# A change to a kernel

A Trainium2 kernel in raw Bass. Each change is traced through the code before it is run; then its result is given, and at the end why.

## The inputs

From the reference program:

~~~python
kernel_name = 'mk_perceiver_d1_seqx_r8_0c5f5b'
~~~

The reference program's inputs, by name, type and shape:

~~~text
x: float32 [4, 32, 256]
ctx_512: float32 [4, 512, 64]
L0_xattn_Wq: float32 [256, 256]
L0_xattn_Wkv_expand: float32 [512, 64]
L0_xattn_Wout: float32 [256, 256]
L0_attn_Wq: float32 [256, 256]
L0_attn_bq: float32 [256]
L0_attn_Bq: float32 [16, 256]
L0_attn_Aq: float32 [256, 16]
L0_attn_Wk: float32 [256, 256]
L0_attn_bk: float32 [256]
L0_attn_Bk: float32 [16, 256]
L0_attn_Ak: float32 [256, 16]
L0_attn_Wv: float32 [256, 256]
L0_attn_bv: float32 [256]
L0_attn_Bv: float32 [16, 256]
L0_attn_Av: float32 [256, 16]
L0_attn_Wo: float32 [256, 256]
L0_attn_bo: float32 [256]
L0_attn_Bo: float32 [16, 256]
L0_attn_Ao: float32 [256, 16]
L0_ffn_router_w: float32 [32, 256]
L0_ffn_expert_bias: float32 [32]
L0_ffn_gate_w: float32 [32, 128, 256]
L0_ffn_up_w: float32 [32, 128, 256]
L0_ffn_down_w: float32 [32, 256, 128]
L0_ffn_shared_gate_w: float32 [128, 256]
L0_ffn_shared_up_w: float32 [128, 256]
L0_ffn_shared_down_w: float32 [256, 128]
~~~

## The kernel

This version passes the check below. Parts that the changes do not touch are left out, as marked.

~~~python
from contextlib import ExitStack
import concourse.bass as bass
from concourse import mybir
F32 = mybir.dt.float32
BF16 = mybir.dt.bfloat16
F32R = mybir.dt.float32r
ALU = mybir.AluOpType
ACT = mybir.ActivationFunctionType
AX_X = mybir.AxisListType.X
B, S, D, L = 4, 32, 256, 64
T = B * S
DC = D // 128
NH, HD = 16, 16
G = 4
NG = NH // G
V1 = HD + 1
R = 16
LORA_SCALE = 8.0 / R
# ... lines 19 to 25 stand in the diff
PAIR = DC * GU + 2 * D
SLOTS = 8
RAW = 8
WHOLE = 4
# ... lines 30 to 37 stand in the diff
ROUTER = EBIAS + E
SMALL = ROUTER + DC * E
# ... lines 40 to 46 stand in the diff
        def pb(name):
            return ctx.enter_context(nc.psum_tensor(name, [128, 512], F32))
        def pb2(name):
# ... lines 50 to 56 stand in the diff
        xwq_sb = sb("xwq_sb", [128, DC, D])
        lora_sb = sb("lora_sb", [128, 2 * D])
        rows_sb = sb("rows_sb", [1, T + D])
        aw_sb = sb("aw_sb", [128, 4, DC * D])
        shared_sb = sb("shared_sb", [128, DC * 2 * I + D])
# ... lines 62 to 71 stand in the diff
        negident = small_sb[:, NEGIDENT:NEGIDENT + 128]
        minus_mean = sb("minus_mean", [128, 128])
        stats = sb("stats", [T, 3, 6])
        moments = sb("moments", [T, 3, 2])
        var_eps = sb("var_eps", [T, 3])
        rstd = sb("rstd", [T, 3])
        clip_at = sb("clip_at", [T, 2])
# ... lines 79 to 87 stand in the diff
        qT = sb("qT", [128, 2, DC, T])
        k_heads = sb("k_heads", [128, DC, G, T])
        v_heads = sb("v_heads", [128, B, NG, G, V1])
        row_max = sb("row_max", [T, 2, DC, 2, G])
        shifted = sb("shifted", [T, 2, 2 * G * S])
        probs = sb("probs", [T, 2, 2 * G * S])
        probsT = sb("probsT", [128, 2, 2, T])
# ... lines 95 to 97 left out
        warm_sb = sb("warm_sb", [128, 128], BF16)
# ... lines 99 to 117 left out
        gu_clip = sb("gu_clip", [T, 4, 2, 2, I])
        h = sb("h", [T, 2, 2, I])
        hT = sb("hT", [128, 2, 2, T])
        xnT_parts = sb("xnT_parts", [128, 2, DC, T], F32R)
        y_sb = sb("y_sb", [T, D])
# ... lines 123 to 135 stand in the diff
        powers_set = sem("powers_set")
        warm_set = sem("warm_set")
        xc_psum = sem("xc_psum")
        xc0_ready = sem("xc0_ready")
        xc1_ready = sem("xc1_ready")
        sq_ready = sem("sq_ready")
        minus_var_psum = sem("minus_var_psum")
# ... lines 143 to 152 stand in the diff
        q_psum = sem("q_psum")
        k_ready = sem("k_ready")
        v_act_ready = sem("v_act_ready")
        v_dve_ready = sem("v_dve_ready")
# ... lines 157 to 162 stand in the diff
        scores_ready = sem("scores_ready")
        max_ready = sem("max_ready")
        shift_ready = sem("shift_ready")
        exp_ready = sem("exp_ready")
        probsT_psum = sem("probsT_psum")
        probsT_act_ready = sem("probsT_act_ready")
        probsT_dve_ready = sem("probsT_dve_ready")
# ... lines 170 to 177 left out
        xf0_ready = sem("xf0_ready")
        xf1_ready = sem("xf1_ready")
# ... lines 180 to 196 left out
        gu_hi_ready = sem("gu_hi_ready")
        gu_lo_ready = [sem(f"gu_lo_ready{c}") for c in range(DC)]
        y_done = sem("y_done")
        fin = sem("fin")
        stored = sem("stored")
# ... lines 202 to 208 stand in the diff
            def load_gu(p):
                if p >= RAW + WHOLE:
                    sp.wait_ge(gu_ready, p - RAW - WHOLE + 2)
                elif p >= RAW:
                    for c in range(DC):
                        sp.wait_ge(gu_lo_ready[c], p - RAW + 1)
                sp.dma_start(gu_raw[:, raw_slot(p)], moe_w[:, p * PAIR:p * PAIR + DC * GU]).then_inc(ld_gu[p], 16)
            def load_dn(p):
                sp.dma_start(dn_w[:, p * 2 * D:(p + 1) * 2 * D], moe_w[:, p * PAIR + DC * GU:(p + 1) * PAIR]
# ... lines 218 to 222 left out
            sp.dma_start(shared_sb[:], shared_w).then_inc(ld["shared"], 16)
# ... lines 224 to 237 left out
        def _(pool):
            nc.gpsimd.memset(warm_sb[:], 1.0).then_inc(warm_set, 1)
            nc.gpsimd.memset(minus_mean[:], -1.0 / D).then_inc(powers_set, 1)
            nc.gpsimd.memset(inv_sqrt_power[:], -0.5).then_inc(powers_set, 1)
            nc.gpsimd.memset(ln_floor[:], 2.0 ** -64).then_inc(powers_set, 1)
            nc.gpsimd.memset(v_heads[:], 0.0).then_inc(zeroed, 1)
            nc.gpsimd.memset(key[:, E:E + K], SENTINEL).then_inc(zeroed, 1)
            nc.gpsimd.memset(score2[:, E:E + 1], 2e-20).then_inc(zeroed, 1)
            pool.wait_ge(zeroed, 3)
            for j in range(G):
                nc.gpsimd.memset(v_heads[j * S:(j + 1) * S, :, :, j, HD], 1.0).then_inc(zeroed, 1)
            pool.wait_ge(zeroed, 3 + G)
            pool.wait_ge(powers_set, 3)
# ... lines 251 to 258 stand in the diff
                cols = slice(c * GU, (c + 1) * GU)
                nc.gpsimd.tensor_tensor(gu_w[:, p % SLOTS, 1, cols], gu_raw[:, raw_slot(p), cols],
                                        gu_w[:, p % SLOTS, 0, cols], ALU.subtract).then_inc(gu_lo_ready[c], 1)
            for p in range(WHOLE, PAIRS):
                for c in range(DC):
                    if (p, c) == (WHOLE + 2, 0):
                        inverse_sqrt(2)
                        pool.wait_ge(gate_ready, 1)
                    gu_low(p, c)
# ... lines 268 to 297 stand in the diff
                    r = slice(64 * g, 64 * g + 64)
                    if a == 0:
                        nc.tensor.matmul(bP[c][:, g, 0:128], causal_sb[:, 0:128], causal_sb[:, 128:],
                                         start=True, stop=False, skip_group_check=True)
                for b in range(B):
                    for g in range(2):
                        r = slice(64 * g, 64 * g + 64)
                        nc.tensor.matmul(bP[c][b * S:(b + 1) * S, g, 0:G * S], qT[r, a, c, b * S:(b + 1) * S],
                                         k_heads[r, c, :, b * S:(b + 1) * S],
                                         start=(a == 1), stop=True, skip_group_check=True).then_inc(scores_ready, 1)
            def transpose_probs(a, c):
                pe.wait_ge(exp_ready, 2 * a + c + 1)
                for g in range(2):
                    last = nc.tensor.transpose(bP[c][:, 0, g * T:(g + 1) * T],
                                               probs[:, c, g * G * S:(g + 1) * G * S], ident)
                last.then_inc(probsT_psum, 1)
            def attend(a, c):
                for g in range(2):
                    for b in range(B):
                        last = nc.tensor.matmul(bP[c][b * S:(b + 1) * S, 1, g * G * V1:(g + 1) * G * V1],
                                                probsT[:, c, g, b * S:(b + 1) * S], v_heads[:, b, 2 * c + g],
                                                start=True, stop=True, skip_group_check=True)
                last.then_inc(pv_ready, 1)
            def transpose_heads(a, c):
                pe.wait_ge(heads_ready, 2 * a + c + 1)
                nc.tensor.transpose(bP[c][:, 0, 0:T], heads_out[:, a, c * 128:(c + 1) * 128], ident
                                    ).then_inc(headsT_psum, 1)
            def add_to_y(a, k, w):
                return nc.tensor.matmul(bY[:, 0:D], heads_outT[:, a, k, :], w[:, k, :],
                                        start=False, stop=(k == DC - 1), skip_group_check=True)
            def add_to_xt(a, k, w, c):
# ... lines 329 to 336 stand in the diff
                nc.tensor.matmul(bP[c][:, 1, 0:T], minus_mean[:], xT_sb[:, 1 - c, :], start=False, stop=True
                                 ).then_inc(xc_psum, 1)
            pe.wait_ge(ld["ctx"], 16)
# ... lines 340 to 389 stand in the diff
            pe.wait_ge(mean_ready, 1)
# ... lines 391 to 434 stand in the diff
            pe.wait_ge(headsT_ready, 3)
            for c in range(DC):
                add_to_xt(1, 0, woc, c)
            add_to_y(1, 0, aw[3])
            pe.wait_ge(headsT_ready, 4)
            for c in range(DC):
                add_to_xt(1, 1, woc, c).then_inc(xt_psum, 1)
            add_to_y(1, 1, aw[3]).then_inc(y_psum, 1)
            def gate_up_whole(n, k):
                return nc.tensor.matmul(bGU[n % 5][:, 0:GU], xfT[:, k, :], gu_raw[:, raw_slot(n - 1), k * GU:(k + 1) * GU],
                                        start=(k == 0), stop=(k == DC - 1))
            def gate_up(n):
                if n > 5:
                    pe.wait_ge(h_ready, n - 4)
                for k in range(DC):
                    if n <= WHOLE:
                        pe.wait_ge(ld_gu[n - 1], 16)
                        last = gate_up_whole(n, k)
                    else:
                        pe.wait_ge(gu_lo_ready[k], n - WHOLE)
                        for a, w in HI_LO:
                            last = nc.tensor.matmul(bGU[n % 5][:, 0:GU], xnT_parts[:, a, k, :],
                                                    gu_w[:, (n - 1) % SLOTS, w, k * GU:(k + 1) * GU],
                                                    start=(k == 0 and a == w == 0), stop=(k == DC - 1 and a == 1))
                last.then_inc(gu_ready, 1)
            def transpose_h(n, width=2):
                pe.wait_ge(h_ready, n + 1)
                for e in range(width):
                    last = nc.tensor.transpose(bHT[n % 2][:, e * T:(e + 1) * T], h[:, n % 2, e, :], ident)
                last.then_inc(hT_psum, 1)
            def down(n):
                pe.wait_ge(ld_dn[n - 1], 16)
                pe.wait_ge(hT_ready, n + 1)
                for e in range(2):
                    at = (n - 1) * 2 * D + e * D
                    last = nc.tensor.matmul(bY[:, 0:D], hT[:, n % 2, e, :], dn_w[:, at:at + D],
                                            start=False, stop=(n == PAIRS and e == 1), skip_group_check=True)
                last.then_inc(y_done, 1)
            pe.wait_ge(ld_gu[0], 16)
            pe.wait_ge(xf0_ready, 1)
            gate_up_whole(1, 0)
            pe.wait_ge(xf1_ready, 1)
            for k in range(DC):
                last = nc.tensor.matmul(bLogits[:, 0:E], xfT[:, k, :], small_sb[:, ROUTER + k * E:ROUTER + (k + 1) * E],
                                        start=(k == 0), stop=(k == DC - 1))
            last.then_inc(logits_ready, 1)
            gate_up_whole(1, 1).then_inc(gu_ready, 1)
            pe.wait_ge(ld["shared"], 16)
            for k in range(DC):
                last = nc.tensor.matmul(bShared[:, 0:2 * I], xfT[:, k, :], shared_sb[:, k * 2 * I:(k + 1) * 2 * I],
                                        start=(k == 0), stop=(k == DC - 1))
            last.then_inc(gu_ready, 1)
# ... lines 487 to 494 left out
            nc.tensor.matmul(bY[:, 0:D], hT[:, 0, 0, :], shared_sb[:, DC * 2 * I:], start=False, stop=False,
                             skip_group_check=True).then_inc(y_done, 1)
            for n in range(2, PAIRS + 1):
                if n + 4 <= PAIRS:
                    gate_up(n + 4)
                transpose_h(n)
                down(n - 1)
# ... lines 502 to 580 stand in the diff
            nc.scalar.activation(e_abs[:], abs_logits[:], ACT.Exp, scale=-1.0).then_inc(e_abs_ready, 1)
            act.wait_ge(e_abs_ready, 1)
            nc.scalar.activation(one_plus[:], e_abs[:], ACT.Identity, bias=1.0).then_inc(one_plus_ready, 1)
            act.wait_ge(one_plus_ready, 1)
# ... lines 585 to 587 left out
            nc.scalar.activation(ln_softplus[:], softplus[:], ACT.Ln, bias=ln_floor[:]
                                 ).then_inc(ln_softplus_ready, 1)
            act.wait_ge(half_power_ready, 1)
            nc.scalar.activation(root[:], half_power[:], ACT.Exp, scale=0.5).then_inc(root_ready, 1)
            nc.scalar.preload_act_table(ACT.Silu)
            def silu_unit(n):
                act.wait_ge(clip_ready, n + 1)
                width = 2 if n else 1
                bank = bGU[n % 5] if n else bShared
                dst = bank[:, 0:width * 2 * I].rearrange("p (e w i) -> p e w i", e=width, w=2)[:, :, 0, :]
                nc.scalar.activation(dst, gu_clip[:, n % 4, 0:width, 0, :], ACT.Silu, scale=rstd[:, 2:3]
                                     ).then_inc(silu_ready, 1)
            def hT_unit(n, width=2):
                act.wait_ge(hT_psum, n + 1)
                nc.scalar.activation(hT[:, n % 2, 0:width], bHT[n % 2][:, 0:width * T], ACT.Copy
# ... lines 603 to 615 left out
        def _(dve):
# ... lines 617 to 621 left out
            def mean_and_variance(n):
# ... lines 623 to 625 left out
                nc.vector.tensor_scalar(var_eps[:, n:n + 1], moments[:, n, 1:2], EPS, None, ALU.add
                                        ).then_inc(var_ready, 1)
            def spread_keys(a, c):
                dve.wait_ge(k_psum, DC * a + c + 1)
                src = bP[c][:, 0, 0:T].unsqueeze(1).to_broadcast([128, G, T])
                mask = hmask.unsqueeze(2).to_broadcast([128, G, T])
                if a == 0:
                    ins = nc.vector.tensor_tensor(k_heads[:, c], src, mask, ALU.mult)
                else:
                    ins = nc.vector.scalar_tensor_tensor(k_heads[:, c], src, small_sb[:, BIASK + c:BIASK + c + 1],
                                                         mask, ALU.add, ALU.mult)
                ins.then_inc(k_ready, 1)
            def shift_half(a, c):
                dve.wait_ge(scores_ready, 8 * (2 * a + c + 1))
                sc = bP[c][:, :, 0:G * S].rearrange("p g (j k) -> p g j k", k=S)
                nc.vector.tensor_reduce(row_max[:, a, c], sc, AX_X, ALU.max).then_inc(max_ready, 1)
                dve.wait_ge(max_ready, 2 * a + c + 1)
# ... lines 643 to 665 stand in the diff
                o = bP[c][:, 1, 0:2 * G * V1].rearrange("p (h d) -> p h d", h=2 * G)
                hs = slice(c * 2 * G, (c + 1) * 2 * G)
                nc.vector.reciprocal(inv_sum[:, a, hs], o[:, :, HD]).then_inc(inv_ready, 1)
                dve.wait_ge(inv_ready, 2 * a + c + 1)
                nc.vector.tensor_tensor(
                    heads_out[:, a, c * 128:(c + 1) * 128].rearrange("p (h d) -> p h d", d=HD), o[:, :, 0:HD],
# ... lines 672 to 724 stand in the diff
            dve.wait_ge(xf0_ready, 1)
            dve.wait_ge(xt_hi_ready, 1)
            nc.vector.tensor_tensor(xnT_parts[:, 1], xfT[:], xnT_parts[:, 0], ALU.subtract).then_inc(xt_lo_ready, 1)
            def clip(n):
                width = 2 if n else 1
                bank = bGU[n % 5] if n else bShared
                dve.wait_ge(gu_ready, max(2, n + 1))
                nc.vector.tensor_scalar(gu_clip[:, n % 4, 0:width], bank[:, 0:width * 2 * I],
# ... lines 733 to 739 stand in the diff
            dve.wait_ge(abs_ready, 1)
            step(nc.vector.tensor_scalar(logits_sb[:], bLogits[:, 0:E], rstd[:, 2:3], None, ALU.mult))
            dve.wait_ge(one_plus_ready, 1)
            step(nc.vector.tensor_scalar(den[:], one_plus[:], -1.0, TINY, ALU.add, ALU.add))
            step(nc.vector.reciprocal(den[:], den[:]))
            step(nc.vector.tensor_tensor(den[:], den[:], e_abs[:], ALU.mult))
            dve.wait_ge(ln_ready, 1)
            step(nc.vector.scalar_tensor_tensor(ratio[:], ln_one_plus[:], TINY, den[:], ALU.add, ALU.mult))
            nc.vector.scalar_tensor_tensor(softplus[:], logits_sb[:], 0.0, ratio[:], ALU.max, ALU.add
# ... lines 749 to 757 left out
            step(nc.vector.tensor_tensor(inv_root[:], inv_root[:], softplus[:], ALU.mult))
            dve.wait_ge(zeroed, 3)
            step(nc.vector.tensor_tensor(score2[:, 0:E], inv_root[:], root[:], ALU.add))
            step(nc.vector.scalar_tensor_tensor(key[:, 0:E], score2[:, 0:E], 0.5, small_sb[:, EBIAS:EBIAS + E],
                                                ALU.mult, ALU.add))
            step(nc.vector.max(top8[:], key[:]))
            step(nc.vector.match_replace(replaced[:], top8[:], key[:], -SENTINEL))
            step(nc.vector.scalar_tensor_tensor(weight[:], replaced[:, 0:E + 1], -SENTINEL, score2[:],
                                                ALU.is_equal, ALU.mult, accum_out=weight_sum[:, 0:1]))
            step(nc.vector.reciprocal(weight_sum[:, 1:2], weight_sum[:, 0:1]))
            nc.vector.tensor_scalar(gate[:], weight[:, 0:E], weight_sum[:, 1:2], rstd[:, 2:3], ALU.mult, ALU.mult
                                    ).then_inc(gate_ready, 1)
            def gate_h(n):
# ... lines 771 to 773 left out
                bank = bGU[n % 5] if n else bShared
                for e in range(2 if n else 1):
                    weight_e = gate[:, (n - 1) * 2 + e:(n - 1) * 2 + e + 1] if n else rstd[:, 2:3]
                    last = nc.vector.scalar_tensor_tensor(h[:, n % 2, e], gu_clip[:, n % 4, e, 1, :], weight_e,
                                                          bank[:, e * 2 * I:e * 2 * I + I], ALU.mult, ALU.mult)
                last.then_inc(h_ready, 1)
# ... lines 780 to 788 left out
            nc.vector.tensor_copy(y_sb[:], bY[:, 0:D]).then_inc(fin, 1)
def kernel(**inputs):
    import ml_dtypes
    import numpy as np
    import concourse.bacc as bacc
    from concourse.bass_utils import run_bass_kernel_spmd
    v = {n: np.asarray(a) for n, a in inputs.items()}
# ... lines 796 to 806 stand in the diff
    causal[:, 128:] = np.tile(np.where(hidden, -1e30, 0.0), (1, G))
    x_mask = np.concatenate([x, causal.astype(ml_dtypes.bfloat16).view(np.float32)], axis=1)
    small = np.zeros((128, SMALL), np.float32)
    small[:, XWO:XWO + DC * D] = chunked(v["L0_xattn_Wout"]).reshape(128, -1)
    small[:, NEGIDENT:NEGIDENT + 128] = -np.eye(128, dtype=np.float32)
    for at, name in ((BIASQ, "q"), (BIASK, "k"), (BIASV, "v"), (BIASO, "o")):
        small[:, at:at + DC] = v["L0_attn_b" + name].reshape(DC, 128).T
    small[:, EBIAS:EBIAS + E] = v["L0_ffn_expert_bias"][None, :]
    small[:, ROUTER:] = chunked(v["L0_ffn_router_w"]).reshape(128, DC * E)
    w_kv = v["L0_xattn_Wkv_expand"].T
    ctx = v["ctx_512"][:, :S].reshape(T, L).T
    ctx_kv = np.concatenate([np.concatenate([ctx, w_kv[:, :D]], axis=1), np.concatenate([ctx, w_kv[:, D:]], axis=1)])
    lora = np.zeros((4, 32, 2 * D), np.float32)
    for m, name in enumerate("kqvo"):
        lora[m, :R, :D] = v["L0_attn_B" + name]
        lora[m, :R, D:] = v["L0_attn_A" + name].T
    lora = lora.reshape(128, 2 * D)
    rows = np.concatenate([np.ones(T, np.float32), v["L0_attn_bo"]])[None, :]
    attn_w = np.stack([chunked(v["L0_attn_W" + m]).reshape(128, DC * D) for m in "kqvo"], axis=1)
    shared_gu = np.concatenate([chunked(v["L0_ffn_shared_gate_w"]), chunked(v["L0_ffn_shared_up_w"])], axis=2)
    shared = np.concatenate([shared_gu.reshape(128, -1), v["L0_ffn_shared_down_w"].T], axis=1)
    gu = np.stack([v["L0_ffn_gate_w"], v["L0_ffn_up_w"]], axis=1)
# ... lines 829 to 835 stand in the diff
    args = {n: nc.dram_tensor(n + "_dram", a.shape, mybir.dt.from_np(a.dtype), kind="ExternalInput").ap()
            for n, a in arrays.items()}
    out = nc.dram_tensor("out_dram", (T, D), F32, kind="ExternalOutput").ap()
    build(nc, out=out, **args)
    r = run_bass_kernel_spmd(nc, [{n + "_dram": a for n, a in arrays.items()}], core_ids=[0])
    return r.results[0]["out_dram"].reshape(B, S, D)
~~~

## The check

Each version is built for the chip and then run in the instruction-level simulator with its race detector on. The run must end, and the outputs must be finite and agree with the reference within bounds. A version can fail by a data race, a semaphore race, a deadlock, NaN or inf, wrong values, a read of memory that it has not written, or a refusal by the build. The simulator fills memory that was never written with NaN and refuses most reads of bytes that still belong to an earlier tile.

## Change 1, to the kernel above

~~~diff
--- before.py
+++ after.py
@@ -19,7 +19,7 @@
 SM_SCALE = HD ** -0.5
 E, I, K = 32, 128, 4
 CLIP = 7.0
-WARM = dict(start=6, keys=1)
+WARM = 6
 EPS = 1e-5
 PAIRS = E // 2
 GU = 4 * I
@@ -30,8 +30,8 @@
 HI_LO = ((0, 0), (0, 1), (1, 0))
 SENTINEL = 3e38
 TINY = 1e-30
-XT, IDENT, CENTRE, HMASK = 0, DC * T, DC * T + 128, DC * T + 256
-HEAD = HMASK + G
+IDENT, CENTRE, HMASK = 0, 128, 256
+CONSTS = HMASK + G
 XWO, NEGIDENT = 0, DC * D
 BIASQ = NEGIDENT + 128
 BIASK, BIASV, BIASO, EBIAS = BIASQ + 2, BIASQ + 4, BIASQ + 6, BIASQ + 8
@@ -40,7 +40,7 @@
 ONES, BO = 0, T
 def raw_slot(p):
     return p if p < RAW else (p - WHOLE) % RAW
-def build(nc, head, x_mask, small, ctx_kv, x_wq, lora, rows, attn_w, shared_w, moe_w, out):
+def build(nc, x_t, consts, x_mask, small, ctx_kv, x_wq, lora, rows, attn_w, shared_w, moe_w, out):
     with ExitStack() as ctx:
         def sb(name, shape, dt=F32):
             return ctx.enter_context(nc.sbuf_tensor(name, shape, dt))
@@ -50,7 +50,8 @@
             return ctx.enter_context(nc.psum_tensor(name, [128, 2, 512], F32))
         def sem(name):
             return ctx.enter_context(nc.semaphore(name))
-        head_sb = sb("head_sb", [128, HEAD])
+        xT_sb = sb("xT_sb", [128, DC, T])
+        consts_sb = sb("consts_sb", [128, CONSTS])
         x_mask_sb = sb("x_mask_sb", [T, D + 128])
         small_sb = sb("small_sb", [128, SMALL])
         ctx_sb = sb("ctx_sb", [2 * L, T + D])
@@ -62,10 +63,9 @@
         gu_raw = sb("gu_raw", [128, RAW, DC * GU])
         gu_w = sb("gu_w", [128, SLOTS, 2, DC * GU], F32R)
         dn_w = sb("dn_w", [128, PAIRS * 2 * D])
-        xT_sb = head_sb[:, XT:XT + DC * T].rearrange("p (c t) -> p c t", c=DC)
-        ident = head_sb[:, IDENT:IDENT + 128]
-        centre = head_sb[:, CENTRE:CENTRE + 128]
-        hmask = head_sb[:, HMASK:HMASK + G]
+        ident = consts_sb[:, IDENT:IDENT + 128]
+        centre = consts_sb[:, CENTRE:CENTRE + 128]
+        hmask = consts_sb[:, HMASK:HMASK + G]
         x_sb = x_mask_sb[:, 0:D]
         causal_sb = x_mask_sb[:, D:].bitcast(BF16)
         xwo = small_sb[:, XWO:XWO + DC * D].rearrange("p (c n) -> p c n", c=DC)
@@ -79,9 +79,12 @@
         inv_sqrt_power = sb("inv_sqrt_power", [T, 1])
         ln_floor = sb("ln_floor", [T, 1])
         xsq = sb("xsq", [128, DC, T])
-        xcT = sb("xcT", [128, 2, DC, T])
+        xcT = sb("xcT", [128, DC, T])
+        xcT2 = sb("xcT2", [128, DC, T])
         xnT = sb("xnT", [128, DC, T])
         xfT = sb("xfT", [128, DC, T])
+        lora_q = sb("lora_q", [128, DC, D])
+        bo_centred = sb("bo_centred", [128, DC])
         wo_sum = sb("wo_sum", [128, DC])
         wo_mean = sb("wo_mean", [128, DC])
         woc = sb("woc", [128, DC, D])
@@ -123,13 +126,13 @@
         bE, bXT0, bXT1, bY = (pb(n) for n in ("bE", "bXT0", "bXT1", "bY"))
         bP = (pb2("bP0"), pb2("bP1"))
         bXT = (bXT0, bXT1)
-        bLora = ((bXT0[:, T:T + D], bXT1[:, T:T + D]), (bE[:, 0:D], bE[:, D:]), (bP[0][:, 1, 0:D], bE[:, 0:D]),
-                 (bY[:, D:], bP[1][:, 1, 0:D]))
+        bLora = (bXT0, bXT1, bE, bE)
+        bBO = bP[1][:, 1, 0:DC]
         bRB = bP[0][:, 0]
         bLogits, bShared = bXT1, bXT0
         bHT = (bXT1, bXT0)
         bGU = (bP[0][:, 0], bP[0][:, 1], bP[1][:, 0], bP[1][:, 1], bE)
-        ld = {n: sem("ld_" + n) for n in ("head", "x", "small", "ctx", "xwq", "lora", "rows", "aw_kq", "aw_vo", "shared")}
+        ld = {n: sem("ld_" + n) for n in ("xT", "consts", "x", "small", "ctx", "xwq", "lora", "rows", "aw_kq", "aw_vo", "shared")}
         ld_gu = [sem(f"ld_gu{p}") for p in range(PAIRS)]
         ld_dn = [sem(f"ld_dn{p}") for p in range(PAIRS)]
         zeroed = sem("zeroed")
@@ -143,10 +146,11 @@
         ln_step = sem("ln_step")
         mean_ready = sem("mean_ready")
         var_ready = sem("var_ready")
-        rstd_ready = sem("rstd_ready")
+        rstd_ready = [sem(f"rstd_ready{n}") for n in range(3)]
         rb_psum = sem("rb_psum")
         xt_psum = sem("xt_psum")
-        xt_ready = sem("xt_ready")
+        xt0_ready = sem("xt0_ready")
+        xt1_ready = sem("xt1_ready")
         xn_ready = sem("xn_ready")
         k_psum = sem("k_psum")
         v_psum = sem("v_psum")
@@ -157,6 +161,10 @@
         q_ready = sem("q_ready")
         lora_psum = [sem(f"lora_psum_{m}") for m in "kqvo"]
         lora_merged = sem("lora_merged")
+        lora_q_ready = sem("lora_q_ready")
+        q_merged = sem("q_merged")
+        bo_psum = sem("bo_psum")
+        bo_ready = sem("bo_ready")
         wo_mean_ready = sem("wo_mean_ready")
         clip_at_set = sem("clip_at_set")
         woc_ready = sem("woc_ready")
@@ -202,7 +210,7 @@
         block = ctx.enter_context(nc.Block())
         @block.sync
         def _(sp):
-            for name, dst, src in (("head", head_sb[:], head), ("xwq", xwq_sb[:], x_wq), ("lora", lora_sb[:], lora),
+            for name, dst, src in (("xT", xT_sb[:], x_t), ("xwq", xwq_sb[:], x_wq), ("lora", lora_sb[:], lora),
                                    ("aw_kq", aw_sb[:, 0:2], attn_w[:, 0:2]), ("small", small_sb[:], small),
                                    ("aw_vo", aw_sb[:, 2:4], attn_w[:, 2:4]), ("rows", rows_sb[:], rows)):
                 sp.dma_start(dst, src).then_inc(ld[name], 16)
@@ -251,8 +259,14 @@
             def inverse_sqrt(n):
                 pool.wait_ge(var_ready, n + 1)
                 nc.gpsimd.tensor_tensor(rstd[:, n:n + 1], var_eps[:, n:n + 1], inv_sqrt_power[:], ALU.pow
-                                        ).then_inc(rstd_ready, 1)
+                                        ).then_inc(rstd_ready[n], 1)
             inverse_sqrt(0)
+            pool.wait_ge(ld["aw_kq"], 16)
+            for c in range(DC):
+                cols = slice(c * D, (c + 1) * D)
+                pool.wait_ge(lora_q_ready, c + 1)
+                nc.gpsimd.tensor_tensor(aw_sb[:, 1, cols], aw_sb[:, 1, cols], lora_q[:, c], ALU.add
+                                        ).then_inc(q_merged, 1)
             inverse_sqrt(1)
             def gu_low(p, c):
                 pool.wait_ge(gu_hi_ready, p - WHOLE + 1)
@@ -268,30 +282,24 @@
         @block.tensor
         def _(pe):
             aw = [aw_sb[:, m].rearrange("p (c n) -> p c n", c=DC) for m in range(4)]
-            def keep_warm(bank, where):
-                for _ in range(WARM[where]):
-                    nc.tensor.matmul(bank, warm_sb[:], warm_sb[:].unsqueeze(1).to_broadcast([128, 4, 128]),
-                                     start=True, stop=True)
             def merge_lora(m, c):
                 r = slice(32 * m, 32 * m + R)
-                shares_bank = (m, c) in ((0, 0), (0, 1), (3, 0))
-                nc.tensor.matmul(bLora[m][c], lora_sb[r, c * 128:(c + 1) * 128], lora_sb[r, D:],
-                                 start=not shares_bank, stop=True, skip_group_check=True).then_inc(lora_psum[m], 1)
+                nc.tensor.matmul(bLora[m][:, c * D:(c + 1) * D], lora_sb[r, c * 128:(c + 1) * 128], lora_sb[r, D:],
+                                 start=True, stop=True).then_inc(lora_psum[m], 1)
             def project_T(which, c, w, x_t, done):
                 for k in range(DC):
                     last = nc.tensor.matmul(bP[c][:, which, 0:T], w[:, k, c * 128:(c + 1) * 128], x_t[:, k, :],
                                             start=(k == 0), stop=(k == DC - 1))
                 last.then_inc(done, 1)
-            def values(bank, x_t, w, chunks, batches):
-                for b in batches:
-                    at = b * NG * HD if bank is bE else (b - B // 2) * NG * HD + 3 * T
+            def values(bank, x_t, w, chunks):
+                for b in range(B):
                     for k in range(chunks):
                         for j in range(G):
                             last = nc.tensor.matmul(
-                                bank[j * S:(j + 1) * S, at:at + NG * HD],
+                                bank[j * S:(j + 1) * S, b * NG * HD:(b + 1) * NG * HD],
                                 x_t(k)[:, b * S:(b + 1) * S],
                                 w(k).rearrange("p (n j d) -> p n j d", j=G, d=HD)[:, :, j, :],
-                                start=(k == 0 and bank is bE), stop=(k == chunks - 1), skip_group_check=True)
+                                start=(k == 0), stop=(k == chunks - 1), skip_group_check=True)
                 last.then_inc(v_psum, 1)
             def scores(a, c):
                 for g in range(2):
@@ -329,8 +337,11 @@
                 return nc.tensor.matmul(bXT[c][:, 0:T], w[:, k, c * 128:(c + 1) * 128], heads_outT[:, a, k, :],
                                         start=False, stop=(k == DC - 1), skip_group_check=True)
             pe.wait_ge(warm_set, 1)
-            keep_warm(bE[:], "start")
-            pe.wait_ge(ld["head"], 16)
+            for _ in range(WARM):
+                nc.tensor.matmul(bE[:], warm_sb[:], warm_sb[:].unsqueeze(1).to_broadcast([128, 4, 128]),
+                                 start=True, stop=True)
+            pe.wait_ge(ld["xT"], 16)
+            pe.wait_ge(ld["consts"], 16)
             pe.wait_ge(powers_set, 3)
             for c in range(DC):
                 nc.tensor.matmul(bP[c][:, 1, 0:T], centre, xT_sb[:, c, :], start=True, stop=False)
@@ -340,50 +351,45 @@
             for c in range(DC):
                 nc.tensor.matmul(bP[c][:, 0, 0:T], ctx_sb[0:L, T + c * 128:T + (c + 1) * 128],
                                  ctx_sb[0:L, 0:T], start=True, stop=True).then_inc(k_psum, 1)
-            keep_warm(bE[:], "keys")
+            values(bY, lambda k: ctx_sb[L:2 * L, 0:T], lambda k: ctx_sb[L:2 * L, T:T + D], 1)
             pe.wait_ge(ld["xwq"], 16)
             pe.wait_ge(xc0_ready, 1)
             pe.wait_ge(xc1_ready, 1)
             for c in range(DC):
-                project_T(1, c, xwq_sb, xcT[:, 0], q_psum)
+                project_T(1, c, xwq_sb, xcT, q_psum)
             pe.wait_ge(sq_ready, DC)
             for k in range(DC):
-                last = nc.tensor.matmul(bY[:, 511:512], xsq[:, k, :], minus_mean[:, 0:1],
-                                        start=(k == 0), stop=(k == DC - 1), skip_group_check=True)
+                last = nc.tensor.matmul(bE[:, 0:1], xsq[:, k, :], minus_mean[:, 0:1],
+                                        start=(k == 0), stop=(k == DC - 1))
             last.then_inc(minus_var_psum, 1)
             pe.wait_ge(ld["x"], 16)
             for c in range(DC):
                 pe.wait_ge(q_ready, c + 1)
                 pe.wait_ge(k_ready, c + 1)
                 scores(0, c)
-            values(bE, lambda k: ctx_sb[L:2 * L, 0:T], lambda k: ctx_sb[L:2 * L, T:T + D], 1, range(B))
-            for c in range(DC):
-                nc.tensor.matmul(bXT[c][:, 0:T], ident, xT_sb[:, c, :], start=True, stop=False, skip_group_check=True)
-            transpose_probs(0, 0)
+            pe.wait_ge(ld["lora"], 16)
             pe.wait_ge(var_ready, 1)
+            for c in range(DC):
+                for m in (0, 1, 3):
+                    merge_lora(m, c)
+                transpose_probs(0, c)
+            pe.wait_ge(v_act_ready, 1)
+            pe.wait_ge(probsT_dve_ready, 1)
+            attend(0, 0)
             nc.tensor.matmul(bY[:, 0:D], ident, x_sb[:], start=True, stop=False, skip_group_check=True)
-            pe.wait_ge(ld["lora"], 16)
-            transpose_probs(0, 1)
-            merge_lora(0, 0)
-            pe.wait_ge(probsT_dve_ready, 1)
-            pe.wait_ge(v_act_ready, 1)
-            pe.wait_ge(v_dve_ready, 1)
-            attend(0, 0)
-            merge_lora(0, 1)
             pe.wait_ge(probsT_act_ready, 1)
             attend(0, 1)
-            merge_lora(1, 0)
-            merge_lora(3, 0)
             transpose_heads(0, 0)
-            merge_lora(1, 1)
-            merge_lora(2, 0)
+            pe.wait_ge(lora_merged, 2)
+            pe.wait_ge(lora_q_ready, 2)
+            for c in range(DC):
+                nc.tensor.matmul(bXT[c][:, 0:T], ident, xT_sb[:, c, :], start=True, stop=False, skip_group_check=True)
             transpose_heads(0, 1)
             pe.wait_ge(ld["small"], 16)
             pe.wait_ge(headsT_ready, 1)
             add_to_y(0, 0, xwo)
             pe.wait_ge(headsT_ready, 2)
             add_to_y(0, 1, xwo).then_inc(y_psum, 1)
-            pe.wait_ge(lora_merged, 2)
             for k in range(DC):
                 for c in range(DC):
                     add_to_xt(0, k, xwo, c)
@@ -391,44 +397,41 @@
             for c in range(DC):
                 nc.tensor.matmul(bXT[c][:, 0:T], moments[:, 1, 0:1].to_broadcast([T, 128]), negident,
                                  start=False, stop=True, skip_group_check=True).then_inc(xt_psum, 1)
-            merge_lora(3, 1)
-            pe.wait_ge(rstd_ready, 2)
+            for c in range(DC):
+                for k in range(DC):
+                    last = nc.tensor.matmul(bBO[:, c:c + 1], (centre if k == c else minus_mean[:]),
+                                            small_sb[:, BIASO + k:BIASO + k + 1], start=(k == 0), stop=(k == DC - 1))
+            last.then_inc(bo_psum, 1)
+            pe.wait_ge(rstd_ready[1], 1)
             nc.tensor.matmul(bRB[:, 0:T], rstd[:, 1:2].to_broadcast([T, 128]), ident, start=True, stop=True
                              ).then_inc(rb_psum, 1)
-            pe.wait_ge(lora_merged, 3)
-            merge_lora(2, 1)
+            pe.wait_ge(lora_merged, 4)
+            for c in range(DC):
+                merge_lora(2, c)
             pe.wait_ge(xn_ready, 1)
-            for c in range(DC):
-                project_T(0, c, aw[0], xnT, k_psum)
-            for c in range(DC):
-                pe.wait_ge(lora_merged, 5 + c)
-                project_T(1, c, aw[1], xnT, q_psum)
+            pe.wait_ge(q_merged, DC)
+            project_T(0, 0, aw[0], xnT, k_psum)
+            project_T(1, 0, aw[1], xnT, q_psum)
+            project_T(0, 1, aw[0], xnT, k_psum)
+            pe.wait_ge(bo_ready, 1)
+            project_T(1, 1, aw[1], xnT, q_psum)
             for c in range(DC):
                 pe.wait_ge(q_ready, DC + c + 1)
                 pe.wait_ge(k_ready, DC + c + 1)
                 scores(1, c)
-            pe.wait_ge(lora_merged, 7)
-            values(bE, lambda k: xnT[:, k, :], lambda k: aw[2][:, k, :], DC, range(B // 2))
-            def add_bias_to_xt(c):
-                for k in range(DC):
-                    nc.tensor.matmul(bXT[c][:, 0:T], (centre if k == c else minus_mean[:]),
-                                     small_sb[:, BIASO + k:BIASO + k + 1].to_broadcast([128, T]),
-                                     start=False, stop=False, skip_group_check=True)
-            pe.wait_ge(xt_ready, 2)
-            add_bias_to_xt(0)
+            pe.wait_ge(lora_merged, 5)
+            values(bE, lambda k: xnT[:, k, :], lambda k: aw[2][:, k, :], DC)
             transpose_probs(1, 0)
-            values(bXT0, lambda k: xnT[:, k, :], lambda k: aw[2][:, k, :], DC, range(B // 2, B))
-            add_bias_to_xt(1)
             transpose_probs(1, 1)
-            pe.wait_ge(probsT_dve_ready, 2)
-            pe.wait_ge(v_act_ready, 2)
-            pe.wait_ge(v_dve_ready, 3)
-            attend(1, 0)
-            pe.wait_ge(probsT_dve_ready, 3)
-            attend(1, 1)
             pe.wait_ge(ld["rows"], 16)
             nc.tensor.matmul(bY[:, 0:D], rows_sb[:, ONES:ONES + T], rows_sb[:, BO:BO + D],
                              start=False, stop=False, skip_group_check=True)
+            pe.wait_ge(v_act_ready, 2)
+            pe.wait_ge(v_dve_ready, 1)
+            pe.wait_ge(probsT_dve_ready, 2)
+            attend(1, 0)
+            pe.wait_ge(probsT_act_ready, 2)
+            attend(1, 1)
             transpose_heads(1, 0)
             transpose_heads(1, 1)
             pe.wait_ge(woc_ready, DC)
@@ -502,79 +505,88 @@
             down(PAIRS)
         @block.scalar
         def _(act):
+            act.dma_start(consts_sb[:], consts).then_inc(ld["consts"], 16)
             act.dma_start(ctx_sb[:], ctx_kv).then_inc(ld["ctx"], 16)
             act.dma_start(x_mask_sb[:], x_mask).then_inc(ld["x"], 16)
             nc.scalar.preload_act_table_set("natural_log_exp_and_others")
             def exp_half(a, c):
                 act.wait_ge(shift_ready, 2 * a + c + 1)
                 if (a, c) == (0, 0):
-                    act.wait_ge(rstd_ready, 1)
+                    act.wait_ge(rstd_ready[0], 1)
                 nc.scalar.activation(probs[:, c], shifted[:, c], ACT.Exp, scale=(SM_SCALE if a else rstd[:, 0:1])
                                      ).then_inc(exp_ready, 1)
-            def copy_v(j, batches, src):
+            def copy_v(j, src):
                 r = slice(j * S, (j + 1) * S)
-                return nc.scalar.activation(v_heads[r, batches.start:batches.stop, :, j, 0:HD],
-                                            src[r].rearrange("p (b n d) -> p b n d", n=NG, d=HD), ACT.Copy)
+                return nc.scalar.activation(v_heads[r, :, :, j, 0:HD],
+                                            src[r, 0:D].rearrange("p (b n d) -> p b n d", n=NG, d=HD), ACT.Copy)
+            def copy_probsT(a):
+                act.wait_ge(probsT_psum, 2 * a + 2)
+                nc.scalar.activation(probsT[:, 1], bP[1][:, 0, 0:DC * T], ACT.Copy).then_inc(probsT_act_ready, 1)
+            def copy_lora_q(c):
+                act.wait_ge(lora_psum[1], DC)
+                nc.scalar.activation(lora_q[:, c], bXT1[:, c * D:(c + 1) * D], ACT.Copy, scale=LORA_SCALE
+                                     ).then_inc(lora_q_ready, 1)
             def gu_high(p):
                 act.wait_ge(ld_gu[p], 16)
                 if p - WHOLE >= SLOTS:
                     act.wait_ge(gu_ready, p - SLOTS + 2)
                 nc.scalar.activation(gu_w[:, p % SLOTS, 0], gu_raw[:, raw_slot(p)], ACT.Copy).then_inc(gu_hi_ready, 1)
             act.wait_ge(xc_psum, 1)
-            nc.scalar.activation(xcT[:, 0, 0], bP[0][:, 1, 0:T], ACT.Copy).then_inc(xc0_ready, 1)
+            nc.scalar.activation(xcT[:, 0], bP[0][:, 1, 0:T], ACT.Copy).then_inc(xc0_ready, 1)
             act.wait_ge(xc0_ready, 1)
-            nc.scalar.activation(xsq[:, 0], xcT[:, 0, 0], ACT.Square).then_inc(sq_ready, 1)
+            nc.scalar.activation(xsq[:, 0], xcT[:, 0], ACT.Square).then_inc(sq_ready, 1)
             act.wait_ge(xc1_ready, 1)
-            nc.scalar.activation(xsq[:, 1], xcT[:, 0, 1], ACT.Square).then_inc(sq_ready, 1)
+            nc.scalar.activation(xsq[:, 1], xcT[:, 1], ACT.Square).then_inc(sq_ready, 1)
+            act.wait_ge(zeroed, 3 + G)
+            act.wait_ge(v_psum, 1)
+            copy_v(0, bY)
             for c in range(DC):
                 act.wait_ge(q_psum, c + 1)
                 nc.scalar.activation(qT[:, 0, c], bP[c][:, 1, 0:T], ACT.Copy).then_inc(q_ready, 1)
+            copy_v(1, bY)
+            copy_v(2, bY)
             exp_half(0, 0)
-            act.wait_ge(zeroed, 3 + G)
-            act.wait_ge(v_psum, 1)
-            copy_v(0, range(B), bE[:, 0:D])
+            copy_v(3, bY).then_inc(v_act_ready, 1)
             exp_half(0, 1)
-            copy_v(1, range(B), bE[:, 0:D]).then_inc(v_act_ready, 1)
-            act.wait_ge(probsT_psum, 2)
-            nc.scalar.activation(probsT[:, 1], bP[1][:, 0, 0:DC * T], ACT.Copy).then_inc(probsT_act_ready, 1)
+            copy_lora_q(0)
+            copy_probsT(0)
+            copy_lora_q(1)
             for c in range(DC):
                 act.wait_ge(headsT_psum, c + 1)
                 nc.scalar.activation(heads_outT[:, 0, c], bP[c][:, 0, 0:T], ACT.Copy).then_inc(headsT_ready, 1)
             gu_high(WHOLE)
-            for c in range(DC):
-                act.wait_ge(xt_psum, c + 1)
-                nc.scalar.activation(xcT[:, 1, c], bXT[c][:, 0:T], ACT.Copy).then_inc(xt_ready, 1)
+            act.wait_ge(xt_psum, 1)
+            nc.scalar.activation(xcT2[:, 0], bXT0[:, 0:T], ACT.Copy).then_inc(xt0_ready, 1)
+            act.wait_ge(bo_psum, 1)
+            nc.scalar.activation(bo_centred[:], bBO, ACT.Copy).then_inc(bo_ready, 1)
             gu_high(WHOLE + 1)
             for c in range(DC):
                 act.wait_ge(q_psum, DC + c + 1)
                 nc.scalar.activation(qT[:, 1, c], bP[c][:, 1, 0:T], ACT.Identity,
                                      bias=small_sb[:, BIASQ + c:BIASQ + c + 1]).then_inc(q_ready, 1)
-            act.wait_ge(lora_merged, 6)
+            act.wait_ge(lora_merged, 4)
             nc.scalar.activation(wo_mean[:], wo_sum[:], ACT.Copy, scale=-1.0 / D).then_inc(wo_mean_ready, 1)
             act.wait_ge(wo_mean_ready, 1)
             for k in range(DC):
                 nc.scalar.activation(woc[:, k], aw_sb[:, 3, k * D:(k + 1) * D], ACT.Identity, bias=wo_mean[:, k:k + 1]
                                      ).then_inc(woc_ready, 1)
             exp_half(1, 0)
+            exp_half(1, 1)
             act.wait_ge(v_psum, 2)
-            copy_v(0, range(B // 2), bE[:, 0:T])
-            exp_half(1, 1)
-            copy_v(1, range(B // 2), bE[:, 0:T])
-            copy_v(2, range(B // 2), bE[:, 0:T])
-            act.wait_ge(v_psum, 3)
-            for j in range(2):
-                last = copy_v(j, range(B // 2, B), bXT0[:, 3 * T:])
-            last.then_inc(v_act_ready, 1)
+            copy_v(0, bE)
+            copy_v(1, bE).then_inc(v_act_ready, 1)
+            copy_probsT(1)
             for c in range(DC):
                 act.wait_ge(headsT_psum, DC + c + 1)
                 nc.scalar.activation(heads_outT[:, 1, c], bP[c][:, 0, 0:T], ACT.Identity,
                                      bias=small_sb[:, BIASV + c:BIASV + c + 1]).then_inc(headsT_ready, 1)
             act.wait_ge(xt_psum, 3)
-            nc.scalar.activation(xfT[:, 0], bXT[0][:, 0:T], ACT.Copy).then_inc(xf0_ready, 1)
+            nc.scalar.activation(xfT[:, 0], bXT[0][:, 0:T], ACT.Identity, bias=bo_centred[:, 0:1]
+                                 ).then_inc(xf0_ready, 1)
             act.wait_ge(xf1_ready, 1)
             act.wait_ge(xf0_ready, 1)
             nc.scalar.activation(xnT_parts[:, 0], xfT[:], ACT.Copy).then_inc(xt_hi_ready, 1)
-            act.wait_ge(rstd_ready, 3)
+            act.wait_ge(rstd_ready[2], 1)
             act.wait_ge(logits_ready, 1)
             nc.scalar.activation(abs_logits[:], bLogits[:, 0:E], ACT.Abs, scale=rstd[:, 2:3]).then_inc(abs_ready, 1)
             act.wait_ge(abs_ready, 1)
@@ -643,23 +655,23 @@
                 nc.vector.tensor_tensor(shifted[:, c].rearrange("p (g j k) -> p g j k", g=2, k=S), sc,
                                         row_max[:, a, c].unsqueeze(3).to_broadcast([T, 2, G, S]), ALU.subtract
                                         ).then_inc(shift_ready, 1)
-            def copy_probsT(a, c):
-                dve.wait_ge(probsT_psum, 2 * a + c + 1)
-                nc.vector.tensor_copy(probsT[:, c], bP[c][:, 0, 0:DC * T]).then_inc(probsT_dve_ready, 1)
-            def copy_v(j, batches, src):
+            def copy_probsT(a):
+                dve.wait_ge(probsT_psum, 2 * a + 1)
+                nc.vector.tensor_copy(probsT[:, 0], bP[0][:, 0, 0:DC * T]).then_inc(probsT_dve_ready, 1)
+            def copy_v(j):
                 r = slice(j * S, (j + 1) * S)
-                return nc.vector.tensor_copy(v_heads[r, batches.start:batches.stop, :, j, 0:HD],
-                                             src[r].rearrange("p (b n d) -> p b n d", n=NG, d=HD))
+                return nc.vector.tensor_copy(v_heads[r, :, :, j, 0:HD],
+                                             bE[r, 0:D].rearrange("p (b n d) -> p b n d", n=NG, d=HD))
             def merge_lora(m, c):
                 cols = slice(c * D, (c + 1) * D)
-                dve.wait_ge(lora_psum[m], c + 1)
-                nc.vector.scalar_tensor_tensor(aw_sb[:, m, cols], bLora[m][c], LORA_SCALE, aw_sb[:, m, cols],
+                dve.wait_ge(lora_psum[m], DC)
+                nc.vector.scalar_tensor_tensor(aw_sb[:, m, cols], bLora[m][:, cols], LORA_SCALE, aw_sb[:, m, cols],
                                                ALU.mult, ALU.add,
                                                accum_out=(wo_sum[:, c:c + 1] if m == 3 else None)
                                                ).then_inc(lora_merged, 1)
             def merge_lora_whole(m):
                 dve.wait_ge(lora_psum[m], DC)
-                nc.vector.scalar_tensor_tensor(aw_sb[:, m], bE[:], LORA_SCALE, aw_sb[:, m], ALU.mult, ALU.add
+                nc.vector.scalar_tensor_tensor(aw_sb[:, m], bLora[m][:], LORA_SCALE, aw_sb[:, m], ALU.mult, ALU.add
                                                ).then_inc(lora_merged, 1)
             def normalise_heads(a, c):
                 dve.wait_ge(pv_ready, 2 * a + c + 1)
@@ -672,53 +684,49 @@
                     inv_sum[:, a, hs].unsqueeze(2).to_broadcast([T, 2 * G, HD]), ALU.mult
                     ).then_inc(heads_ready, 1)
             dve.wait_ge(xc_psum, 2)
-            nc.vector.tensor_copy(xcT[:, 0, 1], bP[1][:, 1, 0:T]).then_inc(xc1_ready, 1)
-            dve.wait_ge(ld["head"], 16)
+            nc.vector.tensor_copy(xcT[:, 1], bP[1][:, 1, 0:T]).then_inc(xc1_ready, 1)
+            dve.wait_ge(ld["consts"], 16)
             spread_keys(0, 0)
             spread_keys(0, 1)
             dve.wait_ge(minus_var_psum, 1)
-            nc.vector.tensor_scalar(var_eps[:, 0:1], bY[:, 511:512], -SM_SCALE ** -2, EPS * SM_SCALE ** -2,
+            nc.vector.tensor_scalar(var_eps[:, 0:1], bE[:, 0:1], -SM_SCALE ** -2, EPS * SM_SCALE ** -2,
                                     ALU.mult, ALU.add).then_inc(var_ready, 1)
             shift_half(0, 0)
             shift_half(0, 1)
-            copy_probsT(0, 0)
-            dve.wait_ge(zeroed, 3 + G)
-            dve.wait_ge(v_psum, 1)
-            copy_v(2, range(B), bE[:, 0:D])
-            copy_v(3, range(B), bE[:, 0:D]).then_inc(v_dve_ready, 1)
+            copy_probsT(0)
             dve.wait_ge(ld["aw_kq"], 16)
             merge_lora(0, 0)
             normalise_heads(0, 0)
+            merge_lora(0, 1)
             normalise_heads(0, 1)
-            merge_lora(0, 1)
-            merge_lora_whole(1)
+            dve.wait_ge(ld["aw_vo"], 16)
+            merge_lora(3, 0)
+            merge_lora(3, 1)
             dve.wait_ge(y_psum, 1)
             nc.vector.bn_stats(stats[:, 1], bY[:, 0:D]).then_inc(ln_step, 1)
             mean_and_variance(1)
-            dve.wait_ge(ld["aw_vo"], 16)
-            merge_lora(3, 0)
-            merge_lora(2, 0)
-            dve.wait_ge(xt_ready, 2)
+            dve.wait_ge(xt_psum, 2)
+            nc.vector.tensor_copy(xcT2[:, 1], bXT1[:, 0:T]).then_inc(xt1_ready, 1)
             dve.wait_ge(rb_psum, 1)
-            nc.vector.tensor_tensor(xnT[:], xcT[:, 1], bRB[:, 0:T].unsqueeze(1).to_broadcast([128, DC, T]), ALU.mult
+            dve.wait_ge(xt0_ready, 1)
+            dve.wait_ge(xt1_ready, 1)
+            nc.vector.tensor_tensor(xnT[:], xcT2[:], bRB[:, 0:T].unsqueeze(1).to_broadcast([128, DC, T]), ALU.mult
                                     ).then_inc(xn_ready, 1)
-            merge_lora(3, 1)
+            merge_lora_whole(2)
             spread_keys(1, 0)
             spread_keys(1, 1)
-            merge_lora(2, 1)
             shift_half(1, 0)
             shift_half(1, 1)
+            copy_probsT(1)
             dve.wait_ge(v_psum, 2)
-            copy_v(3, range(B // 2), bE[:, 0:T]).then_inc(v_dve_ready, 1)
-            copy_probsT(1, 0)
-            dve.wait_ge(v_psum, 3)
-            copy_v(2, range(B // 2, B), bXT0[:, 3 * T:])
-            copy_v(3, range(B // 2, B), bXT0[:, 3 * T:]).then_inc(v_dve_ready, 1)
-            copy_probsT(1, 1)
+            copy_v(2)
+            copy_v(3).then_inc(v_dve_ready, 1)
             normalise_heads(1, 0)
             normalise_heads(1, 1)
             dve.wait_ge(xt_psum, 4)
-            nc.vector.tensor_copy(xfT[:, 1], bXT[1][:, 0:T]).then_inc(xf1_ready, 1)
+            dve.wait_ge(bo_ready, 1)
+            nc.vector.tensor_scalar(xfT[:, 1], bXT[1][:, 0:T], bo_centred[:, 1:2], None, ALU.add
+                                    ).then_inc(xf1_ready, 1)
             dve.wait_ge(y_psum, 2)
             nc.vector.bn_stats(stats[:, 2], bY[:, 0:D]).then_inc(ln_step, 1)
             mean_and_variance(2)
@@ -733,7 +741,7 @@
                                         clip_at[:, 0:1], clip_at[:, 1:2], ALU.min, ALU.max).then_inc(clip_ready, 1)
             def step(ins):
                 link(ins, "route", route_step)
-            dve.wait_ge(rstd_ready, 3)
+            dve.wait_ge(rstd_ready[2], 1)
             for w, bound in enumerate((CLIP, -CLIP)):
                 nc.vector.scalar_tensor_tensor(clip_at[:, w:w + 1], var_eps[:, 2:3], bound, rstd[:, 2:3],
                                                ALU.mult, ALU.mult).then_inc(clip_at_set, 1)
@@ -796,11 +804,10 @@
     def chunked(w):
         return w.T.reshape(DC, 128, w.shape[0]).transpose(1, 0, 2)
     x = v["x"].reshape(T, D)
-    head = np.zeros((128, HEAD), np.float32)
-    head[:, XT:XT + DC * T] = x.T.reshape(DC, 128, T).transpose(1, 0, 2).reshape(128, -1)
-    head[:, IDENT:IDENT + 128] = np.eye(128, dtype=np.float32)
-    head[:, CENTRE:CENTRE + 128] = np.eye(128, dtype=np.float32) - np.float32(1.0 / D)
-    head[:, HMASK:HMASK + G] = np.arange(128)[:, None] // HD % G == np.arange(G)[None, :]
+    consts = np.zeros((128, CONSTS), np.float32)
+    consts[:, IDENT:IDENT + 128] = np.eye(128, dtype=np.float32)
+    consts[:, CENTRE:CENTRE + 128] = np.eye(128, dtype=np.float32) - np.float32(1.0 / D)
+    consts[:, HMASK:HMASK + G] = np.arange(128)[:, None] // HD % G == np.arange(G)[None, :]
     causal = np.zeros((128, 128 + G * S), np.float32)
     causal[:, 0:128] = np.eye(128)
     hidden = np.arange(S)[None, :] > (np.arange(T) % S)[:, None]
@@ -829,7 +836,7 @@
     gu = gu.reshape(PAIRS, GU, DC, 128).transpose(3, 0, 2, 1).reshape(128, PAIRS, DC * GU)
     dn = v["L0_ffn_down_w"].transpose(2, 0, 1).reshape(128, PAIRS, 2 * D)
     moe = np.concatenate([gu, dn], axis=2).reshape(128, -1)
-    arrays = {"head": head, "x_mask": x_mask, "small": small, "ctx_kv": ctx_kv, "x_wq": chunked(v["L0_xattn_Wq"]),
+    arrays = {"x_t": x.T.reshape(DC, 128, T).transpose(1, 0, 2), "consts": consts, "x_mask": x_mask, "small": small, "ctx_kv": ctx_kv, "x_wq": chunked(v["L0_xattn_Wq"]),
               "lora": lora, "rows": rows, "attn_w": attn_w, "shared_w": shared, "moe_w": moe}
     arrays = {n: np.ascontiguousarray(a) for n, a in arrays.items()}
     nc = bacc.Bacc("TRN2", target_bir_lowering=False, num_devices=1)
~~~

### Trace

1. Hunks in order.
- `WARM` becomes 6. `IDENT, CENTRE, HMASK` move into `consts`; `xT_sb` and `consts_sb` replace `head_sb`; `build` takes `x_t` and `consts`.
- `xcT` splits into `xcT` and `xcT2`; `lora_q` and `bo_centred` are added.
- `bLora = (bXT0, bXT1, bE, bE)`, `bBO = bP[1][:, 1, 0:DC]`.
- Semaphores: `rstd_ready` becomes a list, `xt_ready` splits, and `lora_q_ready`, `q_merged`, `bo_psum`, `bo_ready` appear.
- SP loads `xT`; ACT loads `consts`.
- Pool adds `lora_q` into `aw_sb[:, 1]`.
- PE: first values go to `bY`, minus-variance to `bE[:, 0:1]`, LoRA order changes, bias is a 2-column product, and second values use `bE` alone.
- ACT and DVE evacuations are redistributed; host arrays follow.

2. Space and names. `head_sb` held 256+260 columns; the two new tensors hold the same 516. `xcT` plus `xcT2` equals the old `xcT`. Growth is `lora_q` 2048 bytes and `bo_centred` 8 bytes per partition. The total cannot be formed exactly from the printed lines; the large tensors (`gu_w` 65536, `gu_raw` 32768, `dn_w` 32768, `aw_sb` 8192, `gu_clip` 8192) leave room. PSUM stays at four single banks plus two pairs, eight in all. `x_t` has shape [128, DC, T], matching `xT_sb`.

3. Are the constants loaded before use? PE has `pe.wait_ge(ld["xT"], 16)` and `pe.wait_ge(ld["consts"], 16)` before `centre`. DVE has `dve.wait_ge(ld["consts"], 16)` before `spread_keys` reads `hmask`. Each load has its own semaphore, so a count of 16 means all data landed.

4. First values in `bY`. For each b, four j write partitions 32j and columns 64b to 64b+63, one chunk, start and stop both true. A later start clears bits but not data, and the earlier groups are finished. ACT waits `v_psum` 1 and `zeroed` 7, then copies j=0,1,2,3; the last raises `v_act_ready` to 1. The next PE write to `bY` is the identity product, behind `pe.wait_ge(v_act_ready, 1)`. ACT is strict FIFO per the Trainium skill, so the last copy's increment covers the earlier ones. DVE no longer writes first-round `v_heads`, so dropping its `v_dve_ready` and `zeroed` waits leaves nothing exposed.

5. Does placing `copy_v(0, bY)` before the q copies create a cycle? PE issues the values before waiting for `xc0_ready`; `zeroed` comes from Pool's early memsets. `v_psum` 1 therefore needs nothing from later ACT work. `exp_half(0, 0)` needs `shift_ready` 1 and `rstd_ready[0]`, and the latter needs squares that ACT did earlier. No cycle.

6. `bE` sequence: warm matmuls, minus-variance in column 0, LoRA 3, LoRA 2, second values. DVE reads the variance and raises `var_ready`; PE waits `var_ready` 1 before LoRA 3. DVE reads LoRA 3 as merges three and four, and PE waits `lora_merged` 4 before LoRA 2. DVE reads LoRA 2 in `merge_lora_whole(2)`, raising 5, and PE waits 5 before values. Every reuse is closed.

7. `bXT0` and `bXT1` for LoRA 0 and 1: could a reader touch the bank while chunk 1 is being written? The DVE and ACT waits are `lora_psum[m] >= DC`, that is 2, after both chunks. PE waits `lora_merged` 2 and `lora_q_ready` 2 before the `xT_sb` identity product overwrites. `lora_merged` is raised by DVE alone, in the order (0,0),(0,1),(3,0),(3,1),whole 2. The row tiles m=0,1,3 write different banks, so no two of these row tiles meet in a bank.

8. Could PE's earlier waits block those increments? `transpose_probs(0, 0)` needs `exp_ready` 1. LoRA chunk 1 follows, then `transpose_probs(0, 1)` needs `exp_ready` 2; ACT runs `exp_half(0, 1)` before `copy_lora_q(0)`. DVE goes `copy_probsT(0)`, merge (0,0), `normalise_heads(0, 0)`, merge (0,1), `normalise_heads(0, 1)`. PE's `attend(0, 1)` needs `probsT_act_ready` 1, raised after `copy_lora_q(0)`, whose products are already issued. All advance.

9. Pool add: `aw_sb[:, 1, cols]` plus `lora_q[:, c]`, all SBUF, legal for Pool. It waits `ld["aw_kq"]` and `lora_q_ready` c+1. The scale is applied in `copy_lora_q`. Each Q7 core keeps its own partitions. PE waits `q_merged` 2 before `aw[1]`. `inverse_sqrt(1)` now follows these adds, but they depend only on ACT copies that precede its need.

10. Second attention input. `xt_psum` 1 is `bXT0`, 2 is `bXT1`; ACT copies the first, DVE the second. DVE waits `rb_psum`, `xt0_ready` and `xt1_ready` before `xnT`. PE later writes `bXT` only after `xn_ready`. `bRB` is `bP[0][:, 0]`, whose head transpose was read before `headsT_ready` 1.

11. Bias: `bBO` lies in `bP[1][:, 1]`. Its prior content, attend output, was read before `heads_ready` 2, waited in `transpose_heads(0, 1)`. Column 0's two-chunk group ends before column 1 starts, so the bit clear harms nothing. PE waits `bo_ready` 1 before `project_T(1, 1)` overwrites that bank. ACT's own read of `bo_centred` comes after `xt_psum` 3, which PE raises after waiting `bo_ready`; that closes the same-engine read-after-write. DVE waits `bo_ready` directly. Adding the centred bias once per feature matches the removed broadcast product, so values agree.

12. Projections: k0 to `bP[0][:, 0]`, q0 to `bP[0][:, 1]`, k1, then q1. `k_psum` reaches 3 and 4, `q_psum` 3 and 4, matching the readers' order. Concurrent PE writes and DVE reads use different banks of the pair. `scores(1, c)` waits both readers.

13. Second values in `bE`: loop order b, k, j. In each quadrant, chunk 1 of batch b lands before batch b+1 starts, so a start never cuts an open sum. ACT reads partitions 0–63 and DVE 64–127: different quadrants of one bank, which the Trainium skill reports as clean. `v_act_ready` reaches 2 and `v_dve_ready` 1, both waited before `attend(1, 0)`.

14. Second probabilities: DVE waits `probsT_psum` 3, ACT 4; PE issues (1,0),(1,1). `attend(1, 0)` waits `probsT_dve_ready` 2 and `attend(1, 1)` waits `probsT_act_ready` 2. `transpose_heads(1, c)` reuses those banks after these waits. ACT reaches `copy_probsT(1)` after `v_psum` 2, which PE raises before the transposes. `wo_sum` is read at `lora_merged` 4, after (3,1).

15. Tail: `bXT` partial sums keep their bits, since no start follows the identity product. `xf0` and `xf1` are waited before `bXT` becomes shared and logits. `bE` as a gate bank follows the v copies. `rstd_ready[2]` replaces the count of 3 at both printed waits. Omitted lines cannot be checked for old names.

16. Weighing: no fault was met. The riskiest new access is `bBO` inside a live bank, closed by `pe.wait_ge(bo_ready, 1)`; next is `bXT` reuse, closed by `lora_merged` 2 and `lora_q_ready` 2. The version is forecast to pass.

Verdict before the run: it passes the check (chance of passing: 88 in 100).

### Result

The version passed the check. It also gave the right result on a Trainium2 chip.

## Why change 1 passed

A near version failed with a data race:

~~~text
PsumBankConflict: PSUM bank conflict (core 0): Activation READ(bXT1) and the earlier PE WRITE(bXT1) both use PSUM bank 2, partitions 0-31, and nothing orders them: the earlier instruction is PE instruction #61 and engine Activation is only synchronized with PE instructions through #56.
Prior Instruction I-262 :  PE Matmult out=[dt.float32@bXT1_set+256:[[512, 128], [1, 256]]] in=[dt.float32@lora_sb_set+16640:[[512, 16], [1, 256]], dt.float32@lora_sb_set+16512:[[512, 16], [1, 128]]] start_tensor_calc=True stop_tensor_calc=True tile_size=(32, 128) tile_position=(32, 0)  update:S[lora_psum_q]++1
[cut]
~~~

From that version to this one:

~~~diff
--- before.py
+++ after.py
@@ -524,5 +524,5 @@
                 nc.scalar.activation(probsT[:, 1], bP[1][:, 0, 0:DC * T], ACT.Copy).then_inc(probsT_act_ready, 1)
             def copy_lora_q(c):
-                act.wait_ge(lora_psum[1], c + 1)
+                act.wait_ge(lora_psum[1], DC)
                 nc.scalar.activation(lora_q[:, c], bXT1[:, c * D:(c + 1) * D], ACT.Copy, scale=LORA_SCALE
                                      ).then_inc(lora_q_ready, 1)
@@ -665,5 +665,5 @@
             def merge_lora(m, c):
                 cols = slice(c * D, (c + 1) * D)
-                dve.wait_ge(lora_psum[m], c + 1)
+                dve.wait_ge(lora_psum[m], DC)
                 nc.vector.scalar_tensor_tensor(aw_sb[:, m, cols], bLora[m][:, cols], LORA_SCALE, aw_sb[:, m, cols],
                                                ALU.mult, ALU.add,
~~~

The easiest place to break was the new LoRA layout. In `bLora = (bXT0, bXT1, bE, bE)` both 256-column chunks of one matrix share a bank, and for m = 0, 1 and 3 PE issues `transpose_probs(0, 0)` between them. The rule comes from a skill page and the message: engines must be kept apart by PSUM bank and 32-partition quadrant, so disjoint columns are no protection.

`act.wait_ge(lora_psum[1], DC)` and `dve.wait_ge(lora_psum[m], DC)` hold the readers until both chunks have completed. PE overwrites `bXT` only after `lora_merged` 2 and `lora_q_ready` 2.

The near version waited for `c + 1`. After chunk 0, `copy_lora_q(0)` could read `bXT1` columns 0 to 255 while PE wrote the rest. The message names that pair: an Activation READ against the PE Matmult at `bXT1_set+256`, tile_position (32, 0), which is m = 1, updating `lora_psum_q`. ACT was synchronized through #56; the write was #61. The DVE hunk removes the same overlap on `bXT0`; the message does not name that pair. On `bE` the merges of m = 3 were already safe, because DVE runs them after `normalise_heads(0, 0)`, whose `pv_ready` comes from PE products issued after both chunks.

In the kernel before the change, `c + 1` was enough because the chunks merged separately lay in two banks, and m = 1, with both halves in `bE`, used `merge_lora_whole`, which waits `DC`. The near version on a chip: not run.

The trace in hindsight. Step 7 decided it: it asks whether a reader could touch the bank while chunk 1 is written, and closes it with the wait for 2. Step 9 has one false clause: "they depend only on ACT copies". The Pool adds also depend on the DMA through `pool.wait_ge(ld["aw_kq"], 16)`, so `inverse_sqrt(1)` now sits behind that load as well; the step's own earlier sentence lists the wait. The load waits on no Pool work in the printed lines, so no cycle follows. Step 2 left the SBUF total unformed and step 15 left omitted lines unchecked; the build and run settle both. Step 16 ranked `bBO` first, while the near failure was in `bXT1`.

To carry over. When a change packs two separately produced chunks into one PSUM bank, check that each reader waits for the last write of those chunks to that bank and quadrant, not just for its own columns, or that PE waits for the reader before it writes there again.
